# A change to a kernel

A Trainium2 kernel in raw Bass. Each change is traced through the code before it is run; then its result is given, and at the end why.

## The inputs

From the reference program:

~~~python
kernel_name = 'mk_vit_tower_cls_d1_tok_img768_r4_59e121'
~~~

The reference program's inputs, by name, type and shape:

~~~text
x: float32 [4, 3, 512, 192]
cls_tok: float32 [1, 1, 192]
L0_tok_freq_bands: float32 [6]
L0_tok_W: float32 [192, 6912]
L0_attn_norm1_w: float32 [192]
L0_attn_norm2_w: float32 [192]
L0_attn_wq: float32 [192, 512]
L0_attn_wk: float32 [192, 512]
L0_attn_wv: float32 [192, 192]
L0_attn_wo: float32 [192, 192]
L0_attn_bo: float32 [192]
L0_attn_u_param: float32 [8, 64]
L0_attn_v_param: float32 [8, 64]
L0_attn_w_pos: float32 [8, 64, 32]
L0_attn_w1: float32 [192, 384]
L0_attn_b1: float32 [384]
L0_attn_w2: float32 [384, 192]
L0_attn_b2: float32 [192]
L0_ffn_W1_w: float32 [192, 576]
L0_ffn_W1_b: float32 [576]
L0_ffn_W2_w: float32 [192, 192]
L0_ffn_W2_b: float32 [192]
L0_ffn_r_w: float32 [192, 8]
L0_ffn_r_b: float32 [8]
L0_ffn_fc_w: float32 [8, 192, 768]
L0_ffn_fc_b: float32 [8, 768]
L0_ffn_proj_w: float32 [8, 768, 192]
L0_ffn_proj_b: float32 [8, 192]
L0_ffn_ln1_w: float32 [192]
L0_ffn_ln1_b: float32 [192]
L0_ffn_ln2_w: float32 [192]
L0_ffn_ln2_b: float32 [192]
~~~

## The kernel

This version passes the check below. Parts that the changes do not touch are left out, as marked.

~~~python
from contextlib import ExitStack
import math
import numpy as np
import concourse.bass as bass
from concourse import mybir
ALU = mybir.AluOpType
ACT = mybir.ActivationFunctionType
AX = mybir.AxisListType
F32 = mybir.dt.float32
F32R = mybir.dt.float32r
BF16 = mybir.dt.bfloat16
U32 = mybir.dt.uint32
I32 = mybir.dt.int32
B = 4
N = 512
L = N + 1
D = 192
DC = D // 2
BANDS = 6
XK = 3 * D
PADL = L + 1
HALF = PADL // 2
PADX = PADL + 2
WINS = 2 * B
TOK = B * PADL
TILE = 112
TILES = [(t * TILE, min(TILE, L - t * TILE)) for t in range(5)]
NT = len(TILES)
WROWS = 112
H1, DK1, DV1, NPOS = 8, 64, 24, 32
REACH = 256
CHUNK, CHUNKS = 171, 3
POSW = (CHUNK - 1) * (CHUNKS - 1) + CHUNK
H2, DH2 = 12, 16
G4 = 4
VW = 32
FF1 = 2 * D
EXPERTS, TOPK, HID = 8, 2, 4 * D
HC = HID // 128
NO_SIGN = 0x7FFFFFFF
TWO_PI = 6.283185307179586
EPS = 1e-5
BIG = 1e30
GROUPS = [(c0, 2, f) for c0 in (0, 2) for f in range(BANDS)] + [(4, 1, j) for j in range(BANDS // 2)]
UNITS = [(c0 + i, f) for c0, n, f in GROUPS for i in range(n)]
NE = len(GROUPS)
NU = len(UNITS)
BLOCKS = ((0, 128), (128, 64))
class Shared:
# ... lines 50 to 55 stand in the diff
    x_in, w_in = [sem(f"x_in{c}") for c in range(5)], [sem(f"w_in{g}") for g in range(NE)]
    raw_in = [sem(f"raw_in{g}") for g in range(NE)]
    freq_in, ident_in, cls_in, zeroed = sem("freq_in"), sem("ident_in"), sem("cls_in"), sem("zeroed")
    consts_set, edges_set = sem("consts_set"), sem("edges_set")
    rounded, turn_done, aturn_done = sem("rounded"), sem("turn_done"), sem("aturn_done")
    sin_done, cos_done, feat_free, passed = sem("sin_done"), sem("cos_done"), sem("feat_free"), sem("turns_passed")
    w_hi, w_lo, hi_done, lo_done = sem("w_hi"), sem("w_lo"), sem("hi_done"), sem("feat_lo")
    pairs = [g for g in range(NE) if GROUPS[g][1] == 2]
    NPAIR = len(pairs)
    sums_done, tokens_done, stated, aggregated = sem("sums_done"), sem("tokens_done"), sem("stated"), sem("aggregated")
    rooted, inverted, y_ready, h1_ready = sem("rooted"), sem("inverted"), sem("y_ready"), sem("h1_ready")
    h1_flipped, h1_out, kept = sem("h1_flipped"), sem("h1_out"), sem("kept")
    cls_stated, cls_rooted, cls_rows, cls_flipped, cls_cols_set, cls_set = (
        sem("cls_stated"), sem("cls_rooted"), sem("cls_rows"), sem("cls_flipped"), sem("cls_cols_set"), sem("cls_set"))
    attn_in, merge_in, merged, merged_out = sem("attn_in"), sem("merge_in"), sem("merged"), sem("merged_out")
    rows_in, base_set, sums_out = sem("rows_in"), sem("base_set"), sem("sums_out")
    h1_hi, x_first_in, attn_raw_in, attn_hi, attn_lo, merged_hi = (
        sem("h1_hi"), sem("x_first_in"), sem("attn_raw_in"), sem("attn_hi"), sem("attn_lo"), sem("merged_hi"))
    last_group = [max(g for g, (c0, n, _) in enumerate(GROUPS) if c0 <= c < c0 + n) for c in range(5)]
    first_unit = [sum(n for _, n, _ in GROUPS[:g]) for g in range(NE)]
    with ExitStack() as ctx:
        sb = lambda n, sh, dt=F32: ctx.enter_context(nc.sbuf_tensor(n, sh, dt))
        sb("place_rest", [128, 12 * 2 * D - 3 * PADX])
        place = s.place
        raw = place[:, :].rearrange("p (g j n) -> p g j n", g=NPAIR, j=2)
        raw_q, raw_k = (place[:, 2 * H1 * DK1 * i:2 * H1 * DK1 * (i + 1)].rearrange("p (c n) -> p c n", c=2) for i in range(2))
        raw_v = place[:, 4 * H1 * DK1:4 * H1 * DK1 + 2 * H1 * DV1].rearrange("p (c n) -> p c n", c=2)
        x = sb("x", [128, 5, N])
        w = sb("w", [128, 2 * NE, D])
        h1x, h1_stored = s.h1x, s.h1_stored
        feat = sb("feat", [128, NF, 2, 2, N])
        w_parts = sb("w_parts", [128, NPAIR, 2, 2, D], F32R)
        parts = sb("parts", [128, NF, 2, 2, N], F32R)
        near = sb("near", [128, NF, 2, N], I32)
        turn = sb("turn", [128, NF, 2, N])
        aturn = near[:, :, :, :].bitcast(F32)
        tokens, h1_tok = sb("tokens", [128, 4, D]), sb("h1_tok", [128, 4, D])
        b2_rows, base = sb("b2_rows", [128, D]), sb("base", [128, 4, D])
# ... lines 94 to 112 left out
        def _(sp):
# ... lines 114 to 116 left out
            for g in range(NE):
# ... lines 118 to 124 left out
                if g == 1:
                    sp.dma_start(s.ident[:, :], s.d["ident"]).then_inc(ident_in, 16)
# ... lines 127 to 172 left out
        def _(pool):
# ... lines 174 to 184 left out
        def _(dve):
            dve.memset(half_pi[:, :], TWO_PI / 4).then_inc(consts_set, 1)
            dve.memset(eps[:, 0:1], EPS).then_inc(consts_set, 1)
            dve.memset(eps[:, 1:2], EPS * EPS).then_inc(consts_set, 1)
# ... lines 189 to 288 left out
            def cls_norm():
# ... lines 290 to 292 left out
                for k, row in enumerate((s.y_cls[:, :], cls_row[:, 1, :])):
# ... lines 294 to 343 left out
        def _(act):
# ... lines 345 to 374 left out
            def take_h1(i):
                act.wait_ge(h1_stored, i * 16 + 16)
                for c, (_, rows) in enumerate(BLOCKS):
# ... lines 378 to 383 left out
            act.wait_ge(consts_set, 3)
# ... lines 385 to 414 left out
        def _(pe):
# ... lines 416 to 458 left out
            def turn_over(i, src, out, ready, flipped, free, freed):
                pe.wait_ge(free, freed)
                for c, (c0, rows) in enumerate(BLOCKS):
                    for m in range(4):
                        if c == 0:
                            pe.wait_ge(ready, i * 4 + m + 1)
                        mm = pe.transpose(out[c][0:rows, 128 * m:128 * m + 128], src[:, m, c0:c0 + rows], s.ident[:, :])
                    mm.then_inc(flipped, 1)
            def turn_h1(i):
                turn_over(i, h1_tok, flip, h1_ready, h1_flipped, h1_out, i * 2 + 2)
            def last_groups(b):
                for g in range(NE - NF, NE):
                    pe.wait_ge(sin_done, b * NE + g + 1)
                    pe.wait_ge(cos_done, b * NE + g + 1)
                for m in range(4):
                    for g in range(NE - NF, NE):
                        for j in range(2):
                            mm = pe.matmul(sums[m][:, 0:D], feat[:, g % NF, j, 0, 128 * m:128 * m + 128], w[:, 2 * g + j, :],
                                           start=False, stop=g == NE - 1 and j == 1)
                    mm.then_inc(sums_done, 1)
            def image(b, first, last=False):
                for g in range(NE - NF if last else NE):
                    group(b, g, first)
                    if not first and g == 6:
                        turn_h1(b - 1)
                    if first and g == 10:
                        pe.wait_ge(ident_in, 16)
                        pe.wait_ge(cls_rows, 2)
                        for c, (c0, rows) in enumerate(BLOCKS):
                            mm = pe.transpose(cls_flip[0:rows, c:c + 1], cls_row[:, 1, c0:c0 + rows], s.ident[0:1, 0:1])
                        mm.then_inc(cls_flipped, 1)
            image(0, True)
            pe.wait_ge(cls_cols_set, 2)
            with pe.Fori(1, B - 1) as b:
                image(b, False)
            image(B - 1, False, last=True)
            last_groups(B - 1)
            pe.wait_ge(merge_in, 48)
            pe.wait_ge(tokens_done, 4 * B)
            for c in range(2):
                for h in range(H1):
                    pe.matmul(s.bank[c][:, NPOS * h:NPOS * h + NPOS], wqT[:, h, c, :], wpos[:, h, :], start=True, stop=True)
            for h in range(H1):
                r = NPOS * (h % G4)
                mm = pe.matmul(s.bank[2][r:r + NPOS, h // G4:h // G4 + 1], wpos[:, h, :], vT[:, h:h + 1], start=True, stop=True,
# ... lines 504 to 509 stand in the diff
    LAG = 4
    LATE = 3
    RT, MR, TT = 4, 5, LATE + 1
    SLOTS = G4 + 1
    FIRST_SUM = G4 * NT + LATE
    SUMMING = {FIRST_SUM: (0, 1), FIRST_SUM + 1: (2, 3), FIRST_SUM + 2: (4,), FIRST_SUM + 3: (5, 6), FIRST_SUM + 4: (7, 8, 9)}
    SUMMED = {NT: 0, 2 * NT: 1}
    score_pair = lambda g: g % 2
    slot = lambda h: h if h < SLOTS else h - SLOTS
    by_vector = lambda g: g in (4, 6, 8) or g > AHEAD + 2 and g % 2 == 1
    vector_parts = lambda n: sum(by_vector(g) for g in range(n))
    scalar_parts = lambda n: n - vector_parts(n)
    RING = s.RING
    sem = lambda n: s.sem(f"a_{n}")
    (table_set, image_in, made, hi_done, prod_free, repeated_h, repeated_l, part1, rest1, part2, part3, stacked) = (
        sem("table_set"), sem("image_in"), sem("made"), sem("hi_done"),
        sem("prod_free"), sem("repeated_h"), sem("repeated_l"), sem("part1"), sem("rest1"), sem("part2"), sem("part3"),
        [sem(f"stacked{i}") for i in range(2)])
    (pos_done, pos_out_a, pos_out_d, scores_done, biased, exp_done, flipped, put_a, put_d) = (
        sem("pos_done"), sem("pos_out_a"), sem("pos_out_d"), sem("scores_done"), sem("biased"), sem("exp_done"),
        sem("flipped"), sem("put_a"), sem("put_d"))
    passed, cls_kept = sem("passed"), sem("cls_kept")
    stored, bias_in = [sem(f"stored{i}") for i in range(RING)], [sem(f"bias_in{i}") for i in range(MR)]
    (total_inv, weighed, values_done, values_out, wo_done, image_done, pad_set) = (
        sem("total_inv"), sem("weighed"), sem("values_done"), sem("values_out"), sem("wo_done"), sem("image_done"),
        sem("pad_set"))
    PRODS = [("p", 0), ("p", 1), ("q", 0), ("k", 0), ("q", 1), ("k", 1), ("v", (0, 1)), ("v", (2, 3)), ("v", (4,)),
             ("q", 2), ("k", 2), ("q", 3), ("k", 3)]
    K0, Q1, K1 = 3, 4, 5
    EARLY = 6
    EARLY_TILES = {NG - 10: 0, NG - 7: 1, NG - 4: 2}
    early_pair = lambda n, first: ((3, 1, 0, 2, 3, 1) if first else (2, 2, 2, 0, 2, 0))[n]
    late_pair = lambda n: (3, 1, 0, 3, 1, 0, 3)[n - EARLY]
    X_PARTS = {10: 0, 13: 1, 16: 2}
    last_late = lambda n, pair: max([m for m in range(EARLY, n) if late_pair(m) == pair], default=None)
    BEHIND = {2: (6, 0), 3: (6, 1), 4: (7, 1), 5: (8, 0), 6: (9, 1), 7: (10, 0), 8: (10, 1), 9: (11, 0)}
    after_product = lambda n, w: [g for g, place in BEHIND.items() if place == (n, w)]
# ... lines 547 to 550 left out
    first_parts = lambda n: sum({"v": 0, "p": 1}.get(kind, 2) for kind, _ in PRODS[:n])
    NHI = first_parts(NP)
    with ExitStack() as ctx:
# ... lines 554 to 580 left out
        def _(sp):
# ... lines 582 to 629 left out
        def _(pool):
# ... lines 631 to 658 left out
        def _(pe):
            def product(i, n, pair, between=lambda w: None, windows=(0, 1)):
                kind, p = PRODS[n]
                wt = {"p": wqpos, "q": wq, "k": wk, "v": wv}[kind]
                for w in windows:
                    out = pairs[pair][w]
                    if kind != "v" or w < len(p):
                        for t, (weight, c, part) in enumerate(((0, 0, 0), (0, 0, 1), (1, 0, 0), (0, 1, 2), (1, 1, 2))):
# ... lines 667 to 675 left out
            def image(b, more):
# ... lines 677 to 681 left out
                def position(g):
# ... lines 683 to 686 left out
                    if g == 0:
                        pe.wait_ge(prod_free, b * NP + EARLY)
# ... lines 689 to 695 left out
                def score(g):
                    h, t = divmod(g, NT)
                    i0, r = TILES[t]
                    if g < 2:
                        pe.wait_ge(prod_free, b * NP + last_late(NP, score_pair(g)) + 1)
# ... lines 701 to 710 left out
                def flip(g):
                    i0, r = TILES[g % NT]
                    pe.wait_ge(weighed, b * NG + g + 1)
                    if g == 0:
                        pe.wait_ge(prod_free, (b + 1) * NP)
                    for jb in range(NT):
                        if g >= 1 and jb in (0, 3):
                            pe.wait_ge(put_d if jb else put_a, b * NG + g)
                        mm = pe.transpose(pairs[3][jb // 3][0:TILE, TILE * (jb % 3):TILE * (jb % 3) + r],
                                          scores[0:r, g % TT, TILE * jb:TILE * jb + TILE], s.ident[0:r, 0:r])
                    mm.then_inc(flipped, 1)
                def values(hg, w, jb, tiles):
# ... lines 723 to 733 left out
                    for k in range(G4):
                        h = hg * G4 + k
                        mm = pe.matmul(out[VW * k:VW * k + VW, 0:HALF], v[0:rows, jb, VW * h:VW * h + VW],
                                       probsT[0:rows, slot(h), jb, w * HALF:w * HALF + HALF],
                                       start=jb == 0, stop=jb == NT - 1, skip_group_check=True)
                    if jb == NT - 1:
                        mm.then_inc(values_done, 1)
                def project(w):
                    pe.wait_ge(values_out, b * 4 + 2 + w + 1)
                    if more and w == 0:
                        pe.wait_ge(prod_free, b * NP + NP + Q1 + 1)
# ... lines 745 to 749 left out
                def late_product(n):
                    if last_late(n, late_pair(n)) is not None:
                        pe.wait_ge(prod_free, b * NP + last_late(n, late_pair(n)) + 1)
# ... lines 753 to 758 left out
                def early_product(n, w):
# ... lines 760 to 767 left out
                    elif w == 0:
                        pe.wait_ge(prod_free, b * NP + NP + (K0 if n == Q1 else K0 + 1 if n == K1 else n))
                    product(b + 1, n, early_pair(n, False), windows=(w,))
                position(0)
                position(1)
                for n in range(EARLY, NP):
                    late_product(n)
                for g in range(NG):
                    score(g)
                    if g >= LATE:
                        flip(g - LATE)
                    if g + AHEAD < NG:
                        position(g + AHEAD)
                    for n in SUMMING.get(g, ()):
                        values(0, n // NT, n % NT, G4 * NT)
                    for w in range(2):
                        if more and g - w in EARLY_TILES:
                            early_product(EARLY_TILES[g - w], w)
                if more:
                    early_product(K0, 0)
                flip(NG - 3)
                if more:
                    early_product(K0, 1)
                flip(NG - 2)
                if more:
                    early_product(Q1, 0)
                flip(NG - 1)
                if more:
                    early_product(Q1, 1)
                for jb in range(NT):
                    values(1, 0, jb, NG - 2)
                if more:
                    early_product(K1, 0)
                    early_product(K1, 1)
                project(0)
                for jb in range(NT):
                    values(1, 1, jb, NG)
                project(1)
            for n in range(EARLY):
                if n >= Q1:
# ... lines 808 to 816 stand in the diff
            def take(i, n, pair, heads=(0, 1)):
                kind, p = PRODS[n]
                whole = psum2(pair)
                if kind == "v":
                    return
                act.wait_ge(made, i * NP + n + 1)
                if kind == "p":
                    if not isinstance(i, int):
                        act.wait_ge(stacked[p], 16 * 3 * G4 * i)
                    act.activation(halves(parts[:, p, 0, :]), whole, ACT.Identity, bias=s.v_cols[:, p:p + 1]).then_inc(hi_done, 1)
                    return
                for e in heads:
                    h = 2 * p + e
                    dst, src = (q if kind == "q" else kh)[0:DK1, h, 0:PADL], whole[DK1 * e:DK1 * e + DK1]
                    if kind == "q":
                        act.activation(halves(dst), src, ACT.Identity, bias=s.u_cols[DK1 * e:DK1 * e + DK1, h:h + 1]).then_inc(hi_done, 1)
                    else:
                        act.copy(halves(dst), src).then_inc(hi_done, 1)
            def repeat(i, n):
                kind, p = PRODS[n]
                if kind == "k":
                    for e in range(2):
                        h = 2 * p + e
                        act.wait_ge(hi_done, i * NHI + first_parts(n) + e + 1)
                        act.copy(kh[DK1:128, h, 0:PADL], kh[0:DK1, h, 0:PADL].bitcast(F32)).then_inc(repeated_h, 1)
            def second_part(i, p):
                act.wait_ge(rest1, i * 2 + p + 1)
                act.copy(parts[:, p, 1, :], rest[:, :]).then_inc(part2, 1)
            def image(b, more):
                def position_out(g):
                    act.wait_ge(pos_done, b * NG + g + 1)
                    if g >= RT:
                        x = (g - RT) % RING
                        act.wait_ge(stored[x], 16 * (b * (NG // RING) + (g - RT) // RING + 1))
                    act.copy(*position_row(g)).then_inc(pos_out_a, 1)
                def put(g):
                    i0, r = TILES[g % NT]
                    act.wait_ge(flipped, b * NG + g + 1)
# ... lines 855 to 922 left out
            act.activation(s.idle[:, :], s.ident[:, 0:1], ACT.Sqrt)
        @block.vector
        def _(dve):
            dve.tensor_copy(table[:, :], s.raw_table).then_inc(table_set, 1)
            dve.wait_ge(pad_set, 7)
            def take(i, n, pair):
# ... lines 929 to 931 left out
                if kind == "v":
                    for w, t in enumerate(p):
# ... lines 934 to 936 left out
                    out.then_inc(prod_free, 1)
                elif kind == "p":
# ... lines 939 to 946 left out
                    dve.sem_inc(prod_free, 1)
                else:
# ... lines 949 to 961 left out
                    if kind == "q":
                        out.then_inc(prod_free, 1)
                        return
                    dve.wait_ge(s.lo_done, i * H1 + 2 * p + 2)
                    dve.sem_inc(prod_free, 1)
# ... lines 967 to 1051 left out
class GlobalNorm:
    def __init__(self, nc, s, ctx, tag, weight, bias):
        sem = lambda n: s.sem(f"{tag}_{n}")
        sb = lambda n, sh: ctx.enter_context(nc.sbuf_tensor(f"{tag}_{n}", sh, F32))
# ... lines 1056 to 1065 left out
    def tensor(self, pe):
        for c, (_, n) in enumerate(BLOCKS):
# ... lines 1068 to 1070 left out
        for c, (_, n) in enumerate(BLOCKS):
# ... lines 1072 to 1098 left out
def tail_phase(nc, s):
    sem = lambda n: s.sem(f"t_{n}")
    norm2_in, rows_in, chan_in, late_in, h_in = sem("norm2_in"), sem("rows_in"), sem("chan_in"), sem("late_in"), [sem(f"h_in{b}") for b in range(B)]
    consts_set, based, cls_based = sem("consts_set"), sem("based"), sem("cls_based")
# ... lines 1103 to 1114 left out
    c_made, c_out, c_squared, c_rooted, c_inverted, c_scaled, c_flipped1, c_x_hi, c_x_lo = (
        sem("c_made"), sem("c_out"), sem("c_squared"), sem("c_rooted"), sem("c_inverted"), sem("c_scaled"), sem("c_flipped1"),
        sem("c_x_hi"), sem("c_x_lo"))
    c_up_done, c_gelu_done, c_hidden_hi, c_hidden_lo, c_down_done, c_added, c_stated, c_rooted4, c_inverted4, c_z_ready, c_flipped2, c_z_out = (
        sem("c_up_done"), sem("c_gelu_done"), sem("c_hidden_hi"), sem("c_hidden_lo"), sem("c_down_done"), sem("c_added"),
        sem("c_stated"), sem("c_rooted4"), sem("c_inverted4"), sem("c_z_ready"), sem("c_flipped2"), sem("c_z_out"))
    stated, aggregated = sem("stated"), sem("aggregated")
    MC, DA = FF1 // 128, D + 1
    TERMS = ((0, 0), (0, 1), (1, 0))
    SCALE = -1.0 / float(np.sqrt(np.float32(L)))
    block_rows = lambda k: slice(DC * k, DC * k + DC + k)
    with ExitStack() as ctx:
        sb = lambda n, sh, dt=F32: ctx.enter_context(nc.sbuf_tensor(f"t_{n}", sh, dt))
        w1, w2 = s.m_w1[0:DC + 1], s.m_w2
        w1_parts, w2_parts = sb("w1_parts", [DC + 1, 2, 2, FF1], F32R), sb("w2_parts", [128, 2, MC, D], F32R)
# ... lines 1130 to 1133 left out
        whole, hidden = sb("whole", [128, 2, MC, N // 2]), sb("hidden", [128, 2, 2, MC, N // 2], F32R)
# ... lines 1135 to 1148 left out
        c_x = sb("c_x", [DC + 1, 2, 2, B], F32R)
        c_whole, c_hidden = sb("c_whole", [128, MC, B]), sb("c_hidden", [128, 2, MC, B], F32R)
# ... lines 1151 to 1154 left out
        UP, DOWN, CHAIN, P0, P1 = (0, 1), 2, 3, (4, 5), (6, 7)
        CHAINS = (3, 2, 0, 1)
        flip_pair = lambda b, c: P0 if b >= 2 and c else P1
        bank = s.bank
        block = ctx.enter_context(nc.Block(no_gpsimd_drain=True))
        @block.sync
        def _(sp):
# ... lines 1162 to 1181 left out
        def _(pool):
            consts = ((eps[:, :], EPS), (ones_row[:, :], 1.0), (x[DC:DC + 1, :, 0].bitcast(F32), 1.0), (x[DC:DC + 1, :, 1].bitcast(F32), 0.0),
                      (c_x[DC:DC + 1, 0].bitcast(F32), 1.0), (c_x[DC:DC + 1, 1].bitcast(F32), 0.0),
# ... lines 1185 to 1187 left out
            for n, (ap, value) in enumerate(consts):
                if n == 6:
                    pool.wait_ge(c_out, 1)
                    pool.wait_ge(rows_in, 32)
                    pool.tensor_tensor(s.h_cls[:, :], s.h_cls[:, :], c_y[:, :], ALU.add).then_inc(cls_based, 1)
                    pool.wait_ge(cls_based, 1)
                    pool.tensor_tensor(s.h_cls[:, :], s.h_cls[:, :], b2_rows[0:B, :], ALU.add).then_inc(cls_based, 1)
                    pool.wait_ge(cls_based, 2)
                pool.memset(ap, value).then_inc(consts_set, 1)
                pool.wait_ge(consts_set, n + 1)
        @block.tensor
        def _(pe):
            def cls_project():
                for hg in range(2):
                    pe.matmul(bank[DOWN][0:B, 0:D], s.on_cls[:, hg, :], s.wo[:, hg, :], start=hg == 0, stop=False)
                pe.wait_ge(consts_set, 2)
                pe.matmul(bank[DOWN][0:B, 0:D], ones_row[:, :], s.y_cls[:, :], start=False, stop=True).then_inc(c_made, 1)
            def flip1(b):
                for c in range(2):
                    for m in range(4):
                        if c == 0:
                            pe.wait_ge(scaled, b * 4 + m + 1)
                        mm = pe.transpose(bank[P0[c]][0:DC, 128 * m:128 * m + 128], yn[:, m, DC * c:DC * c + DC], s.ident[:, :])
                    mm.then_inc(flipped1, 1)
            def cls_flip1():
                pe.wait_ge(c_scaled, 1)
                for c in range(2):
                    mm = pe.transpose(bank[CHAIN][0:DC, B * c:B * c + B], c_yn[:, DC * c:DC * c + DC], s.ident[0:B, 0:B])
                mm.then_inc(c_flipped1, 1)
            def up(b, w):
                n = 2 * b + w
                pe.wait_ge(x_lo, b * 2 + 2)
                for m in range(MC):
                    if n * MC + m >= 2:
                        pe.wait_ge(gelu_done, n * MC + m - 1)
                    for t, (pw, px) in enumerate(TERMS):
                        for c in range(2):
# ... lines 1225 to 1243 stand in the diff
                                           start=m == t == 0, stop=m == MC - 1 and t == 2)
                mm.then_inc(down_done, 1)
            def cls_down():
                pe.wait_ge(c_hidden_lo, 1)
                for m in range(MC):
                    for t, (ph, pw) in enumerate(TERMS):
                        mm = pe.matmul(bank[CHAIN][0:B, 0:D], c_hidden[:, ph, m, :], w2_parts[:, pw, m, :], start=m == t == 0,
                                       stop=m == MC - 1 and t == 2)
                mm.then_inc(c_down_done, 1)
            def cls_flip2():
                pe.wait_ge(c_z_ready, 1)
                for c, (c0, n) in enumerate(BLOCKS):
                    mm = pe.transpose(bank[CHAIN][0:n, B * c:B * c + B], c_z[:, c0:c0 + n], s.ident[0:B, 0:B])
                mm.then_inc(c_flipped2, 1)
            def gram_of(b):
                pe.wait_ge(z_ready, b * 4 + 4)
                for k in range(2):
                    out = bank[CHAINS[b]][0:DC + k, DA * k:DA * k + DA]
                    for m in range(4):
                        pe.matmul(out, z_tok[:, b, m, block_rows(k)], z_tok[:, b, m, :], start=m == 0, stop=False)
                    mm = pe.matmul(out, c_mask[:, b, block_rows(k)], c_z[:, :], start=False, stop=True)
                mm.then_inc(gram_done, 1)
            def flip2(b):
                pe.wait_ge(z_ready, b * 4 + 4)
                for c, (c0, n) in enumerate(BLOCKS):
                    for m in range(4):
                        mm = pe.transpose(bank[P1[c]][0:n, 128 * m:128 * m + 128], z_tok[:, b, m, c0:c0 + n], s.ident[:, :])
                    mm.then_inc(flipped2, 1)
            def keys_of(b):
                pe.wait_ge(gram_out, b + 1)
                for i in range(2):
                    for k in range(2):
                        mm = pe.matmul(bank[CHAINS[b]][0:DC + i, D * i:D * i + D], gram[0:DC + k, b % 2, k, block_rows(i)], cw1[0:DC + k, k, D:2 * D],
                                       start=k == 0, stop=k == 1)
                mm.then_inc(keyed, 1)
            def gates_of(b):
                pe.wait_ge(keyed_out, b + 1)
# ... lines 1281 to 1285 left out
            def turn(b):
                for c in range(2):
                    pe.wait_ge(weighed, b * 2 + c + 1)
                    mm = pe.transpose(bank[CHAINS[b]][0:DC, DC * c:DC * c + DC], weights[:, b % 2, c, :], s.ident[0:DC, 0:DC])
# ... lines 1290 to 1293 left out
                for k in range(2):
                    for c in range(2):
                        pe.matmul(out[:, D * k + DC * c:D * k + DC * c + DC], cwvT[:, c, 128 * k:128 * k + 128], weightsT[:, b % 2, c, :],
                                  start=True, stop=True)
                for c in range(2):
                    mm = pe.matmul(out[0:DC, 2 * D + c:2 * D + c + 1], weightsT[:, b % 2, c, :], cwvT[:, c, 256:257], start=True, stop=True)
                mm.then_inc(mixed, 1)
            def mixed_values(b, c):
                pe.wait_ge(mixed_out, b + 1)
                pe.wait_ge(z_out_a, b + 1)
                pe.wait_ge(z_out_d, b + 1)
                if b or c:
                    pe.wait_ge(o_out, 2 * b + c)
                for w in range(2):
                    for k in range(2):
                        mm = pe.matmul(bank[P0[w]][0:DC, 0:HALF], mix[:, b % 2, k, c, :], zT[:, k, b, HALF * w:HALF * w + HALF],
                                       start=k == 0, stop=k == 1)
                mm.then_inc(o_done, 1)
            def flip3(b, c):
                pe.wait_ge(loaded[b], 32)
                pair = flip_pair(b, c)
                if b < 2 and c:
                    pe.wait_ge(flipped_out_a, b + 1)
                elif b in (1, 2) and not c:
                    pe.wait_ge(flipped_out_d, b)
                elif b == 2:
                    pe.wait_ge(o_out, 2 * B)
                elif b == 3:
                    pe.wait_ge((flipped_out_a, flipped_out_d)[c], b)
                for m in range(4):
                    pe.transpose(bank[pair[m // 2]][0:DC, 128 * (m % 2):128 * (m % 2) + 128], rows[:, b, m, DC * c:DC * c + DC], s.ident[:, :])
                pe.transpose(bank[pair[1]][0:DC, 256:257], last_row[:, b, DC * c:DC * c + DC], s.ident[0:1, 0:1]).then_inc(flipped3, 1)
            def result(b, c, pair):
                pe.wait_ge(flipped_out_a, b + 1)
                pe.wait_ge(flipped_out_d, b + 1)
                for w in range(2):
                    for k in range(2):
                        mm = pe.matmul(bank[pair[w]][:, 0:HALF], cw2[:, k, 128 * c:128 * c + 128], o[:, b % 2, k, w * HALF:w * HALF + HALF],
# ... lines 1332 to 1348 stand in the diff
            pe.wait_ge(c_gelu_done, 1)
            cls_down()
            pe.wait_ge(x_lo, 4)
            flip1(2)
            up(1, 1)
            pe.wait_ge(added_h, 2)
            down(1, 0)
            up(2, 0)
            pe.wait_ge(added_h, 3)
            down(1, 1)
            pe.wait_ge(x_lo, 6)
            flip1(3)
            up(2, 1)
            pe.wait_ge(added_h, 4)
            down(2, 0)
            up(3, 0)
            pe.wait_ge(added_h, 5)
            down(2, 1)
            up(3, 1)
            pe.wait_ge(added_h, 6)
            down(3, 0)
# ... lines 1370 to 1377 stand in the diff
            pe.wait_ge(z_out_a, 1)
            pe.wait_ge(z_out_d, 1)
            flip2(1)
            keys_of(0)
            pe.wait_ge(added_h, 2 * B)
            gram_of(1)
            gates_of(0)
            pe.wait_ge(z_out_a, 2)
            pe.wait_ge(z_out_d, 2)
            flip2(2)
            keys_of(1)
            pe.wait_ge(gelu_done, 2 * B * MC)
            gram_of(2)
            turn(0)
            gates_of(1)
            mix_of(0)
            keys_of(2)
            pe.wait_ge(x_lo, 2 * B)
            mixed_values(0, 0)
            pe.wait_ge(z_out_a, 3)
            pe.wait_ge(z_out_d, 3)
            flip2(3)
            turn(1)
            mixed_values(0, 1)
            mix_of(1)
            gram_of(3)
            mixed_values(1, 0)
            gates_of(2)
            keys_of(3)
            mixed_values(1, 1)
            turn(2)
            pe.wait_ge(z_out_a, 4)
            pe.wait_ge(z_out_d, 4)
            flip3(0, 0)
            mix_of(2)
            flip3(0, 1)
            mixed_values(2, 0)
            gates_of(3)
            pe.wait_ge(consts_set, 11)
# ... lines 1417 to 1443 left out
        def _(act):
# ... lines 1445 to 1449 left out
            def split_x(b):
                for c in range(2):
                    act.wait_ge(flipped1, b * 2 + c + 1)
                    if b >= 2:
                        act.wait_ge(up_done, (b - 1) * 2 * MC)
                    act.activation(x[0:DC, b % 2, 0, c, :], bank[P0[c]][0:DC, :], ACT.Copy, scale=norm2[:, c:c + 1]).then_inc(x_hi, 1)
            def gelu(b, w):
# ... lines 1457 to 1459 left out
                for m in range(MC):
                    act.wait_ge(up_done, n * MC + m + 1)
                    act.activation(whole[:, w, m, :], bank[UP[(n * MC + m) % 2]][:, 0:N // 2], ACT.Gelu).then_inc(gelu_done, 1)
                act.wait_ge(gelu_done, (n + 1) * MC)
# ... lines 1464 to 1501 left out
            act.wait_ge(consts_set, 1)
# ... lines 1503 to 1509 left out
            act.copy(w1_parts[:, 0], w1).then_inc(w_hi, 1)
# ... lines 1511 to 1518 left out
            for c in range(2):
                act.activation(c_x[0:DC, 0, c, :], bank[CHAIN][0:DC, B * c:B * c + B], ACT.Copy, scale=norm2[:, c:c + 1]).then_inc(c_x_hi, 1)
# ... lines 1521 to 1523 left out
            act.wait_ge(c_up_done, 1)
            act.activation(c_whole[:, :, :], bank[CHAIN][:, 0:MC * B].rearrange("p (m n) -> p m n", m=MC), ACT.Gelu).then_inc(c_gelu_done, 1)
# ... lines 1526 to 1568 left out
        def _(dve):
# ... lines 1570 to 1667 left out
            dve.tensor_tensor(w1_parts[:, 1], w1, w1_parts[:, 0].bitcast(F32), ALU.subtract).then_inc(w_lo, 1)
# ... lines 1669 to 1674 left out
            for c in range(2):
                dve.wait_ge(c_x_hi, 2)
                dve.scalar_tensor_tensor(out=c_x[0:DC, 1, c, :], in0=bank[CHAIN][0:DC, B * c:B * c + B], scalar=norm2[:, c:c + 1],
                                         in1=c_x[0:DC, 0, c, :].bitcast(F32), op0=ALU.mult, op1=ALU.subtract).then_inc(c_x_lo, 1)
# ... lines 1679 to 1692 left out
            dve.tensor_tensor(s.h_cls[:, :], bank[CHAIN][0:B, 0:D], s.h_cls[:, :], ALU.add).then_inc(c_added, 1)
# ... lines 1694 to 1711 left out
            dve.wait_ge(consts_set, 8)
# ... lines 1713 to 1720 left out
            for b in range(B):
                masked_row = dve.tensor_scalar(c_mask[:, b, :], c_z[:, :], s.ident[0:B, b:b + 1], None, ALU.mult)
            masked_row.then_inc(c_z_out, 1)
            dve.wait_ge(c_flipped2, 1)
            dve.wait_ge(consts_set, 10)
            dve.tensor_copy(zT[:, 0, :, 0:1], bank[CHAIN][:, 0:B].unsqueeze(2))
            dve.tensor_copy(zT[0:64, 1, :, 0:1], bank[CHAIN][0:64, B:2 * B].unsqueeze(2)).then_inc(c_z_out, 1)
# ... lines 1728 to 1750 left out
            dve.wait_ge(consts_set, 15)
# ... lines 1752 to 1773 left out
def experts_phase(nc, s):
# ... lines 1775 to 1792 left out
    TERMS = ((0, 0), (0, 1), (1, 0))
    UP, OUT = ((0, 1), (2, 3)), ((4, 5), (6, 7))
# ... lines 1795 to 1799 left out
    with ExitStack() as ctx:
# ... lines 1801 to 1820 left out
        def _(sp):
            def expert(b, k):
                return sp.value_load(index[0:1, b * 8 + k:b * 8 + k + 1], min_val=0, max_val=EXPERTS - 1)
            def load(p):
                b, k = divmod(p, TOPK)
                e = expert(b, k)
                if p >= TOPK:
                    sp.wait_ge(w_lo, 3 * (p - TOPK + 1))
                for part, cols in enumerate(HALVES):
                    sp.dma_start(fc[:, k, :, cols], s.d["e_fc"][bass.ds(e, 1), :, :, cols].rearrange("e p c n -> (e p) c n")).then_inc(fc_in[k][part], 16)
                if b == 0:
                    sp.dma_start(fb[:, b, k], s.d["e_fcb"][bass.ds(e, 1)].rearrange("e p c -> (e p) c")).then_inc(fb_first_in[k], 16)
                sp.dma_start(proj[:, k], s.d["e_proj"][bass.ds(e, 1)].rearrange("e p c n -> (e p) c n")).then_inc(proj_in[k], 16)
            sp.wait_ge(indexed, 1)
            for k in range(TOPK):
                load(k)
            sp.wait_ge(indexed, B)
            for b in range(B):
                for k in range(TOPK):
                    e = expert(b, k)
                    sp.dma_start(pb[:, b, k], s.d["e_pb"][bass.ds(e, 1)].rearrange("e p c -> (e p) c")).then_inc(bias_in, 16)
                    if b:
                        sp.dma_start(fb[:, b, k], s.d["e_fcb"][bass.ds(e, 1)].rearrange("e p c -> (e p) c")).then_inc(fb_in, 16)
            for p in range(TOPK, PASSES):
                load(p)
        @block.gpsimd
        def _(pool):
            pool.memset(x[:, :, :, :, PADL:PADL + 2].bitcast(F32), 0.0).then_inc(set_done, 1)
            pool.wait_ge(set_done, 1)
            pool.memset(hidden[:, :, :, PADL:PADL + 2].bitcast(F32), 0.0).then_inc(set_done, 1)
            pool.wait_ge(set_done, 2)
            pool.memset(ones[:, :], 1.0).then_inc(set_done, 1)
            pool.wait_ge(set_done, 3)
        @block.tensor
        def _(pe):
            norm.tensor(pe)
            pe.wait_ge(averaged, 2)
            for b in range(B):
                for c, (_, n) in enumerate(BLOCKS):
# ... lines 1860 to 1865 stand in the diff
                pe.matmul(s.bank[OUT[1][1]][:, 0:8 * B], ones[:, :], both_exps[:, 1, :, :].rearrange("p b n -> p (b n)"), start=True, stop=True).then_inc(spread, 1)
            def up(n):
                b, k, m = split(n)
                if n % (TOPK * HC) == 0:
                    pe.wait_ge(x_hi, 3 * b + 3)
                    pe.wait_ge(x_lo, b + 1)
                if n == 0:
                    pe.wait_ge(block_lo, 1)
                elif n == 1 or m in (0, HC // 2):
                    pe.wait_ge(w_lo, 3 * (n // HC) + 1 + m // (HC // 2))
                if n >= 2:
                    pe.wait_ge(gelu_done, n - 1)
                cols = slice(128 * m, 128 * m + 128)
                for w in range(2):
                    out, tokens = s.bank[UP[n % 2][w]][:, 0:WIDE], slice(w * HALF, w * HALF + WIDE)
                    for t, (pw, px) in enumerate(TERMS):
                        pe.matmul(out, fc_parts[:, k, pw, cols], x[:, b % 2, px, 0, tokens], start=t == 0, stop=False)
                    for px in range(2):
                        mm = pe.matmul(out, fc_stack[:, k, cols], x[:, b % 2, px, 1, tokens], start=False, stop=px == 1)
                mm.then_inc(up_done, 1)
            def down(n, windows=(0, 1)):
                b, k, m = split(n)
                if m == 0:
                    pe.wait_ge(w_lo, 3 * (n // HC) + 3)
                    if n:
                        pe.wait_ge(added, 3 * (n // HC))
                pe.wait_ge(hidden_lo, n + 1)
                for w in windows:
                    tokens = slice(w * HALF, w * HALF + WIDE)
                    for t, (pw, ph) in enumerate(TERMS):
                        pe.matmul(s.bank[OUT[0][w]][:, 0:WIDE], proj_parts[:, k, pw, m, :], hidden[:, ph, m, tokens],
                                  start=m == t == 0, stop=m == HC - 1 and t == 2)
                    for ph in range(2):
                        mm = pe.matmul(s.bank[OUT[1][w]][:, 0:WIDE], proj_stack[:, k, m, :], hidden[:, ph, m, tokens],
                                       start=m == ph == 0, stop=m == HC - 1 and ph == 1)
                if len(windows) == 2:
                    mm.then_inc(down_done, 1)
                elif m == HC - 1:
# ... lines 1904 to 1915 left out
        def _(act):
# ... lines 1917 to 1983 left out
        def _(dve):
# ... lines 1985 to 2007 left out
            def add_biases(b):
                dve.wait_ge(x_lo, b + 1)
                dve.wait_ge(x_hi, 3 * b + 3)
                for c, (_, n) in enumerate(BLOCKS):
# ... lines 2012 to 2017 left out
            def add_out(p):
# ... lines 2019 to 2021 left out
                for i, (c, rows) in enumerate(((0, slice(0, 128)), (1, slice(0, 64)), (1, slice(64, 128)))):
# ... lines 2023 to 2031 left out
            def finish_half(w):
# ... lines 2033 to 2037 left out
                for i, (c, rows) in enumerate(((1, slice(0, 64)), (0, slice(0, 128)), (1, slice(64, 128)))):
# ... lines 2039 to 2048 left out
                if w:
                    for c, (_, n) in enumerate(BLOCKS):
# ... lines 2051 to 2065 left out
            for i, values in enumerate((score, top)):
# ... lines 2067 to 2105 left out
                    finish_half(0)
                    finish_half(1)
                    continue
                add_out(p)
                if k == TOPK - 1:
                    statistics(b, 0)
                    statistics(b, 1)
            dve.wait_ge(aggregated, 2 * B)
def output_phase(nc, s):
    sem = lambda n: s.sem(f"o_{n}")
    normed_a, normed_d, flipped, cls_flipped, summed, cls_summed, stored = (
        sem("normed_a"), sem("normed_d"), sem("flipped"), sem("cls_flipped"), sem("summed"), sem("cls_summed"), sem("stored"))
    BANKS, BANK0, CLS = 5, 3, 2
    with ExitStack() as ctx:
        norm = GlobalNorm(nc, s, ctx, "g2", s.ln2_w, s.ln2_b)
        block = ctx.enter_context(nc.Block(no_gpsimd_drain=True))
        where = [(b, w) for b in range(B) for w in range(2)]
        def store(queue, which):
            for n in which:
                b, w = where[n]
                queue.wait_ge(summed, n + 1)
                i0 = 1 + 256 * w
                queue.dma_start(s.out[b, i0:i0 + 256, :].rearrange("(m p) d -> p m d", p=128), s.h[:, b, 2 * w:2 * w + 2, :]).then_inc(stored, 16)
        @block.vector
        def _(dve):
            norm.vector(dve)
            def normalize(b):
                dve.tensor_scalar(s.yT[0:64, 1, b, :], s.yT[0:64, 1, b, :], norm.scale[0:64, 1:2], norm.shift[0:64, 1:2],
                                  ALU.mult, ALU.add).then_inc(normed_d, 1)
            normalize(0)
            for n, (b, w) in enumerate(where):
                if w == 0 and b + 1 < B:
                    normalize(b + 1)
                dve.wait_ge(flipped, n + 1)
                h = s.h[:, b, 2 * w:2 * w + 2, :]
                dve.tensor_tensor(h, s.bank[BANK0 + n % BANKS][:, 0:2 * D].rearrange("p (m n) -> p m n", m=2), h, ALU.add).then_inc(summed, 1)
            dve.wait_ge(cls_flipped, 1)
            dve.tensor_tensor(s.h_cls[:, :], s.bank[CLS][0:B, 0:D], s.h_cls[:, :], ALU.add).then_inc(cls_summed, 1)
# ... lines 2144 to 2149 stand in the diff
                if n >= BANKS:
                    pe.wait_ge(summed, n - BANKS + 1)
                for i in range(2):
                    i0 = 1 + 256 * w + 128 * i
                    for c, (c0, _) in enumerate(BLOCKS):
                        mm = pe.transpose(s.bank[BANK0 + n % BANKS][:, D * i + c0:D * i + c0 + 128], s.yT[:, c, b, i0:i0 + 128], s.ident[:, :])
                mm.then_inc(flipped, 1)
            for c, (c0, rows) in enumerate(BLOCKS):
                mm = pe.transpose(s.bank[CLS][0:B, c0:c0 + rows], s.yT[0:rows, c, :, 0:1].rearrange("p b n -> p (b n)"), s.ident[0:rows, 0:rows])
            mm.then_inc(cls_flipped, 1)
        @block.scalar
        def _(act):
            norm.scalar(act)
            act.wait_ge(norm.shifted, 1)
            for b in range(B):
                act.activation(s.yT[:, 0, b, :], s.yT[:, 0, b, :], ACT.Identity, bias=norm.shift[:, 0:1],
                               scale=norm.scale[:, 0:1]).then_inc(normed_a, 1)
            store(act, range(1, 2 * B, 2))
        @block.sync
        def _(sp):
            store(sp, range(0, 2 * B, 2))
            sp.wait_ge(cls_summed, 1)
            sp.dma_start(s.out[:, 0, :], s.h_cls[:, :]).then_inc(stored, 16)
            sp.wait_ge(stored, 16 * (2 * B + 1))
def program(nc, d):
    with ExitStack() as ctx:
        s = Shared()
        s.d, s.out = d, d["out"]
        sb = lambda n, sh, dt=F32: ctx.enter_context(nc.sbuf_tensor(n, sh, dt))
        in_use = []
        def semaphore(name):
            in_use.append(nc.alloc_semaphore(name=name))
            return in_use[-1]
        def free_semaphores():
            nc.clear_and_free_semaphores(in_use)
            in_use.clear()
            nc.all_engine_barrier()
        s.sem = semaphore
        s.psum = ctx.enter_context(nc.psum_tensor("psum", [128, 8, 512], F32))
        s.bank = [s.psum[:, i, :] for i in range(8)]
        s.ident = sb("ident", [128, 128])
# ... lines 2191 to 2219 left out
def position_table():
# ... lines 2221 to 2230 left out
    for c, k in enumerate(starts):
        t[:, :, (CHUNK - 1) * c:(CHUNK - 1) * c + CHUNK] = whole[:, k:k + CHUNK]
    return t.reshape(3 * NPOS, POSW + 1)
def layouts(i):
# ... lines 2235 to 2246 left out
    for u, (c, f) in enumerate(UNITS):
# ... lines 2248 to 2306 left out
    a["ident"] = np.eye(128, dtype=f32)
# ... lines 2308 to 2320 left out
~~~

## The check

Each version is built for the chip and then run in the instruction-level simulator with its race detector on. The run must end, and the outputs must be finite and agree with the reference within bounds. A version can fail by a data race, a semaphore race, a deadlock, NaN or inf, wrong values, a read of memory that it has not written, or a refusal by the build. The simulator fills memory that was never written with NaN and refuses most reads of bytes that still belong to an earlier tile. The race detector takes semaphore waits and drains, with what follows from them, as order. Queue order serves between TensorE's matmuls and transposes, except in the row-tile case below; on another engine it does not order a compute instruction's write after an earlier compute instruction's read, whatever the distance. It also counts as data races, when nothing orders them, two engines on one PSUM bank and 32-partition quadrant, reads included; two matmuls from different row tiles of one tiling mode into one bank and quadrant; and two Pool instructions in which different Q7 cores both read or both write the same 16 partitions, the cores being counted from each operand's start partition. A wait on an engine's compute instruction covers its earlier compute instructions. Most reads of SBUF or PSUM bytes last written under another tensor's name are refused, padding included.

## Change 1, to the kernel above

~~~diff
--- before.py
+++ after.py
@@ -50,6 +50,9 @@
     pass
 def stand_alone(eng, passed):
     eng.sem_inc(passed, 1)
+def keep_warm(pe, s, bank, n):
+    for _ in range(n):
+        pe.matmul(s.bank[bank][:, 384:512], s.ident[:, :], s.ident[:, :], start=True, stop=True, skip_group_check=True)
 def embed_phase(nc, s):
     NF = 3
     sem = s.sem
@@ -504,6 +507,7 @@
                                skip_group_check=True)
             mm.then_inc(merged, 1)
             turn_h1(B - 1)
+            keep_warm(pe, s, 3, 6)
 def attention_phase(nc, s):
     NG = H1 * NT
     AHEAD = 10
@@ -808,9 +812,12 @@
                     pe.wait_ge(prod_free, n - Q1 + 1)
                 product(0, n, early_pair(n, True))
             pe.sem_inc(image_done, 2)
+            pe.wait_ge(prod_free, 1)
+            keep_warm(pe, s, 7, 16)
             with pe.Fori(0, B - 1) as b:
                 image(b, True)
             image(B - 1, False)
+            keep_warm(pe, s, 4, 8)
             pe.wait_ge(image_done, 2 * (B + 1))
         @block.scalar
         def _(act):
@@ -1225,19 +1232,22 @@
                             mm = pe.matmul(bank[UP[(n * MC + m) % 2]][:, 0:N // 2], w1_parts[0:DC + c, pw, c, 128 * m:128 * m + 128],
                                            x[0:DC + c, b % 2, px, c, N // 2 * w:N // 2 * w + N // 2], start=t == c == 0, stop=t == 2 and c == 1)
                     mm.then_inc(up_done, 1)
-            def cls_up():
-                pe.wait_ge(c_x_lo, 2)
-                pe.wait_ge(consts_set, 6)
-                for m in range(MC):
-                    for t, (pw, px) in enumerate(TERMS):
-                        for c in range(2):
-                            mm = pe.matmul(bank[CHAIN][:, B * m:B * m + B], w1_parts[0:DC + c, pw, c, 128 * m:128 * m + 128],
-                                           c_x[0:DC + c, px, c, :], start=t == c == 0, stop=t == 2 and c == 1)
-                mm.then_inc(c_up_done, 1)
+            def cls_up(m):
+                if m == 0:
+                    pe.wait_ge(c_x_lo, 2)
+                    pe.wait_ge(consts_set, 6)
+                for t, (pw, px) in enumerate(TERMS):
+                    for c in range(2):
+                        mm = pe.matmul(bank[CHAIN][:, B * m:B * m + B], w1_parts[0:DC + c, pw, c, 128 * m:128 * m + 128],
+                                       c_x[0:DC + c, px, c, :], start=t == c == 0, stop=t == 2 and c == 1)
+                if m == MC - 1:
+                    mm.then_inc(c_up_done, 1)
             def down(b, w):
                 n = 2 * b + w
                 pe.wait_ge(hidden_lo, n + 1)
                 for j in range(2):
+                    if n == 0 and j:
+                        cls_up(1)
                     for m in range(MC):
                         for t, (ph, pw) in enumerate(TERMS):
                             mm = pe.matmul(bank[DOWN][:, D * j:D * j + D], hidden[:, w, ph, m, 128 * j:128 * j + 128], w2_parts[:, pw, m, :],
@@ -1332,17 +1342,20 @@
                                        start=k == 0, stop=k == 1)
                 mm.then_inc(out_done, 1)
             cls_project()
+            keep_warm(pe, s, 7, 6)
             flip1(0)
             cls_flip1()
+            keep_warm(pe, s, 7, 8)
             pe.wait_ge(w_lo, 1)
             pe.wait_ge(consts_set, 4)
             up(0, 0)
             flip1(1)
             up(0, 1)
-            cls_up()
+            cls_up(0)
             pe.wait_ge(w_lo, 2)
             pe.wait_ge(c_out, 1)
             down(0, 0)
+            cls_up(2)
             up(1, 0)
             pe.wait_ge(added_h, 1)
             down(0, 1)
@@ -1370,8 +1383,10 @@
             pe.wait_ge(added_h, 7)
             down(3, 1)
             pe.wait_ge(c_added, 1)
+            keep_warm(pe, s, 0, 2)
             cls_flip2()
             flip2(0)
+            keep_warm(pe, s, 0, 4)
             pe.wait_ge(chan_in, 16 * 5)
             pe.wait_ge(c_z_out, 2)
             gram_of(0)
@@ -1860,6 +1875,7 @@
                     mm = pe.matmul(s.bank[2][0:1, EXPERTS * b:EXPERTS * b + EXPERTS], mean[0:n, c, b:b + 1], s.e_rw[0:n, c, :],
                                    start=c == 0, stop=c == 1)
             mm.then_inc(scores_done, 1)
+            keep_warm(pe, s, 5, 16)
             def spread_gates():
                 pe.wait_ge(set_done, 3)
                 pe.wait_ge(gated, 1)
@@ -2144,6 +2160,7 @@
         @block.tensor
         def _(pe):
             norm.tensor(pe)
+            keep_warm(pe, s, 0, 5)
             for n, (b, w) in enumerate(where):
                 pe.wait_ge(normed_a, b + 1)
                 pe.wait_ge(normed_d, b + 1)
~~~

### Trace

1. The hunks in order.
- `keep_warm(pe, s, bank, n)` is new: n fp32 matmuls of `s.ident` by `s.ident` into `s.bank[bank][:, 384:512]`, all 128 partitions, `start=True`, no wait, no increment.
- Embed: bank 3, 6 times, after `turn_h1(B - 1)`.
- Attention: `wait_ge(prod_free, 1)` and bank 7, 16 times, before the loop; bank 4, 8 times, after `image(B - 1, False)`.
- Tail: `cls_up` takes `m`; its waits stay with m = 0, `c_up_done` with m = 2; `cls_up(1)` sits inside `down(0, 0)`.
- Tail order: bank 7 (6, then 8 times) around `flip1(0)` and `cls_flip1()`; `cls_up(0)` before and `cls_up(2)` after `down(0, 0)`.
- Tail: bank 0 twice before `cls_flip2()`, 4 times after `flip2(0)`.
- Experts: bank 5, 16 times, after `scores_done`.
- Output: bank 0, 5 times, after `norm.tensor(pe)`.

2. Operands. Both inputs are the SBUF tensor `ident` [128, 128] fp32, and the output of 128 fp32 columns lies inside one bank. `s.ident` is loaded with `ident_in`, and TensorE passes `pe.wait_ge(ident_in, 16)` in image 0 of the embed phase, before the first call. The Trainium skill, "PSUM — Partial Sum Buffer", states that a first matmul clears the written-bits of the whole bank, and that two engines on one bank and quadrant collide even on disjoint columns. Each call therefore needs two tests: no open accumulation group in the bank, and no ScalarE or VectorE access to the bank left unordered.

3. Embed, bank 3. Is a reader of bank 3 still active? If `sums[m]` occupies banks 0 to 3, `pe.wait_ge(tokens_done, 4 * B)` orders the reads of the sums before this point. The merge products use banks 0, 1 and 2. `turn_h1(3)` writes `flip`, and `cls_flip` is another PSUM user; their banks are defined in lines left out. The printed lines show no access to bank 3 after `tokens_done` = 16.

4. Attention, bank 7. The definition of `pairs` is left out; four pairs of two windows fit eight banks, and pair 3 would be banks 6 and 7. For image 0, `early_pair(n, True)` gives 3, 1, 0, 2, 3, 1. Pair 3 is written by product 0 and again by product 4 (Q1 = 4).
- Before product 4 TensorE waits `prod_free` ≥ 4 − 4 + 1 = 1, so product 0 is out of pair 3.
- Before product 5 it waits `prod_free` ≥ 5 − 4 + 1 = 2.
- The new `pe.wait_ge(prod_free, 1)` is weaker than that and adds no order.

5. Who reads product 4? `PRODS[4]` is `("q", 1)`. ScalarE's `take` waits `act.wait_ge(made, i * NP + n + 1)`, which is `made` ≥ 5, then reads `whole[DK1 * e:DK1 * e + DK1]` for e = 0, 1 with `whole = psum2(pair)` and `halves(dst)`: both windows of the pair, all four quadrants over the two heads. VectorE's `take` ends the q case with `out.then_inc(prod_free, 1)`. One increment comes per product (v, p, q and k branches each end in one), so pair 3 is released from product 4 at `prod_free` = 5.

6. The count is tested against the existing waits. The next writer of pair 3 is `late_product(6)`, since `late_pair(6)` = 3 and EARLY = 6. `last_late(6, 3)` is None, so its printed wait is skipped. Ahead of it `position(0)` runs `pe.wait_ge(prod_free, b * NP + EARLY)`, which is `prod_free` ≥ 6 for b = 0. That wait releases all six early products and agrees with the count of step 5. It stands inside `image`, after the new `keep_warm(pe, s, 7, 16)`.

7. The order at the call is then: product 4 increments `made` to 5; ScalarE and VectorE start reading pair 3; TensorE issues product 5 into pair 1, then 16 matmuls into pair 3's second bank with only `prod_free` ≥ 2 behind it. Neither direction has a semaphore: the matmuls increment nothing and the readers wait only on `made`. The readers take columns up to HALF = 257, the matmuls write 384 to 511, but the conflict is counted per bank and quadrant. If `pairs[3]` holds bank 7 this is an unordered pair on every schedule. Under the pairing (2k, 2k+1) only pairs freed at `prod_free` ≥ 2 are safe, and none is: pair 3 is reused by product 4, pair 1 by product 5, pair 0 needs 3 and pair 2 needs 4. So whichever pair bank 7 belongs to, its last early product is unreleased, provided the four pairs cover all eight banks and that product uses both windows, which holds for every kind except a short v.

8. Attention, bank 4. After the last image, `project(1)` has waited `values_out` ≥ 12 + 2 + 1 + 1 = 16. The bank that `project` writes and its reader are left out, and `image_done` ≥ 10 is waited only after the call. This one stays open.

9. The split `cls_up`. Each m opens and closes its own group in bank 3 (CHAIN), columns 4m to 4m + 3, six matmuls back to back. `down(0, 0)` writes bank 2, and `cls_up(1)` falls between the groups j = 0 and j = 1. A later `start` clears bits and leaves the finished data. The earlier readers of bank 3 are covered by `c_x_lo` ≥ 2, which itself follows `c_x_hi` ≥ 2. ScalarE reads the bank after `c_up_done`, now raised after `down(0, 0)`, which needs `hidden_lo` ≥ 1 and `w_lo` ≥ 2. A cycle exists only if ScalarE or VectorE place the class gelu ahead of those producers; `act.wait_ge(c_up_done, 1)` stands at about line 1524, after three omitted lines.

10. Tail, bank 7 at the start: P1 = (6, 7) is first written by `flip2(0)`, much later, and the attention phase's block has ended, so no reader is live.

11. Tail, bank 0. `up(3, 1)` has n = 7 and writes banks (21, 22, 23) % 2 = 1, 0, 1. `down(3, 1)` waits `hidden_lo` ≥ 8, which follows the hidden split of that window and so `gelu_done` = 24. The next use is `gram_of(2)`, CHAINS[2] = 0, later in the TensorE queue. Both calls are ordered.

12. Experts, bank 5 is OUT[0][1], first written by `down(0)` with `start`. Output, bank 0 lies outside banks 3 to 7 and CLS = 2. In both phases the bank used by `GlobalNorm.tensor` is left out.

13. Weighing. The build has nothing to refuse in the printed operands, and space does not change. The embed call has no printed conflict. The first fault in program order is the bank 7 call of the attention phase: TensorE writes while ScalarE and VectorE read the product left in that pair, with `prod_free` ≥ 2 held where 5 is needed. It does not depend on timing and ranks above the possible conflict on bank 4 and the possible cycle on `c_up_done`, both later. The forecast is a PSUM bank conflict reported as a data race.

Verdict before the run: it fails with a data race (chance of passing: 10 in 100).

### Result

The version failed with a data race.

~~~text
PsumBankConflict: PSUM bank conflict (core 0): Activation READ(psum) and the earlier PE WRITE(psum) both use PSUM bank 7, partitions 0-31, and nothing orders them: the earlier instruction is PE instruction #1404 and engine Activation is only synchronized with PE instructions through #1378.
Prior Instruction I-4030 :  PE Matmult out=[dt.float32@psum_set+3968:[[4096, 128], [1, 128]]] in=[dt.float32@ident_set:[[128, 128], [1, 128]], dt.float32@ident_set:[[128, 128], [1, 128]]] start_tensor_calc=True stop_tensor_calc=True tile_size=(128, 128) tile_position=(0, 0) 
Current Instruction I-5955 : ACT Activation wait:S[a_made]>=5 out=[dt.float32r@a_q_set+1028:[[4112, 64], [1, 514]]] in=[dt.float32@psum_set+3072:[[4096, 64], [512, 2], [1, 257]], dt.float32@u_cols_set+2:[[8, 64], [1, 1]], 1, 0] func=ActivationFunctionType.Identity  update:S[a_hi_done]++1
~~~

## Trying a fix

Step 7 found it: PE #1404 writes bank 7; Activation's `made` >= 5 read at +3072 spans banks 6 and 7, product 4's pair 3. `position(0)`'s existing count, EARLY, must precede the call. Step 8's bank 4 call likely repeats the slip, so `image_done` must precede it.

~~~diff
--- before.py
+++ after.py
@@ -813,11 +813,11 @@
                 product(0, n, early_pair(n, True))
             pe.sem_inc(image_done, 2)
-            pe.wait_ge(prod_free, 1)
+            pe.wait_ge(prod_free, EARLY)
             keep_warm(pe, s, 7, 16)
             with pe.Fori(0, B - 1) as b:
                 image(b, True)
             image(B - 1, False)
+            pe.wait_ge(image_done, 2 * (B + 1))
             keep_warm(pe, s, 4, 8)
-            pe.wait_ge(image_done, 2 * (B + 1))
         @block.scalar
         def _(act):
~~~

At `prod_free` = 6 all early products are released, the count under which `late_product(6)` already overwrites pair 3. `position(0)` asks for it anyway, so a new deadlock is unlikely. The bank 4 call now follows the image's last wait, which likely covers its readers. What remains is a fault hidden so far: the `c_up_done` order, or the banks of `GlobalNorm.tensor` against banks 5 and 0. Passing is favoured. Chance of passing: 73 in 100.

The patched version passed the check.

The run confirms the bank 7 wait; the patched version was not run on a chip. "EARLY, must precede the call" is too strong: by step 5's count 5 suffices, provided that VectorE's left-out lines put its increment after ScalarE's reads (not run), so 6 gives up overlap with product 5's evacuation. "`image_done` must precede it" is not proven: step 8 left bank 4 open, its readers are left out, and no run tested that hunk alone. It gives up overlap with the last image's end.

## Why change 1 failed

By the Trainium skill, "PSUM — Partial Sum Buffer", two engines on one bank and quadrant need an order, even on disjoint columns. Before the change the wait in `position(0)` protected the pair, because no TensorE write to it stood between product 4 and that wait. By that page a chip is harmed when the two accesses overlap in time: `PSUM_COLLISION`, status 1004, and wrong values read (not run).

The trace in hindsight. Step 7 decided it, on the counts of steps 4 to 6. Steps 4 and 7 assumed that pair 3 is banks 6 and 7; the message confirms it. "The readers wait only on `made`" in step 7 is printed for ScalarE only; VectorE's waits are left out, and the message names ScalarE alone.

Steps 3, 8, 9, 11 and 12 also rested on left-out lines. The patched version keeps the split `cls_up` and the calls on banks 3, 5 and 0, so those doubts are settled for the simulator, not for the chip. It moves the bank 4 call, so its run does not settle step 8's doubt about the original place.

To carry over. When matmuls are added into a PSUM bank, even into unused columns, find every ScalarE or VectorE access to the quadrants of that bank that they write. Each needs an order with the added matmuls, by semaphore waits and drains, with what follows from them, since disjoint columns do not separate two engines on one bank and quadrant. For the readers of a product, compute the semaphore value that releases it and compare it with the value TensorE has already waited for.
